# A change to a kernel

A Trainium2 kernel in Tile. Each change is traced through the code before it is run; then its result is given, and at the end why.

## The inputs

The reference program's inputs, by name, type and shape:

~~~text
L0_attn_x: float32 [2, 2048, 512]
L0_attn_Wq: float32 [512, 2048]
L0_attn_Wk: float32 [512, 2048]
L0_attn_Wv: float32 [512, 2048]
L0_attn_Wa: float32 [512, 16]
L0_attn_ba: float32 [16]
L0_attn_Wb: float32 [512, 16]
L0_attn_bb: float32 [16]
L0_attn_Wg: float32 [512, 2048]
L0_attn_Wo: float32 [2048, 512]
L0_attn_qcw: float32 [2048, 4]
L0_attn_qcb: float32 [2048]
L0_attn_kcw: float32 [2048, 4]
L0_attn_kcb: float32 [2048]
L0_attn_vcw: float32 [2048, 4]
L0_attn_vcb: float32 [2048]
L0_attn_ln_w: float32 [128]
L0_attn_ln_b: float32 [128]
L0_ffn_topk_idx: int32 [2, 256, 4]
L0_ffn_topk_weight: float32 [2, 256, 4]
L0_ffn_gate_weight: float32 [16, 352, 512]
L0_ffn_up_weight: float32 [16, 352, 512]
L0_ffn_down_weight: float32 [16, 512, 352]
~~~

## The kernel

This version passes the check below.

~~~python
from contextlib import ExitStack
import concourse.bass as bass
import concourse.tile as tile
from concourse import mybir
from concourse._compat import with_exitstack
F32 = mybir.dt.float32
I32 = mybir.dt.int32
AF = mybir.ActivationFunctionType
ALU = mybir.AluOpType
PSUM = bass.MemoryType.PSUM
DRAM = bass.MemoryType.DRAM
P = 128
NB, T, HID = 2, 2048, 512
H, D, KS = 16, 128, 4
C = 128
NC = T // C
BLK = 512
NBK = T // BLK
CB = BLK // C
NKT = HID // P
HG = 2
NP = H // HG
NHC = HG * NC
Q = 32
NQ = C // Q
NE, FI, TOPK, NFT = 16, 352, 4, 512
FT = [(0, 128), (128, 128), (256, 96)]
FC = NFT // P
NT = NFT * TOPK // P + NE - 1
EW = 2 * NKT * FI + len(FT) * HID
EPS = 1e-5
DW = C + 1
K_ID, K_LE, K_LT, K_GT, K_ONE, K_NEG, K_COL, K_ROW = range(8)
N_CONST = 8
@with_exitstack
def block_kernel(ctx, tc, x, wq, wk, wv, wg, wo, wa, wb, ba, bb, par, consts,
                 topk_idx, topk_w, ew, out):
    nc = tc.nc
    cp = ctx.enter_context(tc.tile_pool(name="const", bufs=1))
    dp = ctx.enter_context(tc.tile_pool(name="spill", bufs=1, space=DRAM))
    ps_p = ctx.enter_context(tc.tile_pool(name="ps_p", bufs=2, space=PSUM))
    ps_l = ctx.enter_context(tc.tile_pool(name="ps_l", bufs=3, space=PSUM))
    ps_c = ctx.enter_context(tc.tile_pool(name="ps_c", bufs=2, space=PSUM))
    ps_o = ctx.enter_context(tc.tile_pool(name="ps_o", bufs=1, space=PSUM))
    def bank(pool, tag):
        return pool.tile([P, 512], F32, tag=tag, name=tag)
    cst = cp.tile([P, N_CONST, P], F32)
    nc.sync.dma_start(out=cst, in_=consts.rearrange("p (n j) -> p n j", j=P))
    ident = cst[:, K_ID, :]
    def over(m, *dims):
        a = cst[:, m, :]
        return bass.AP(a.tensor, a.offset, [a.ap[0], *[(0, d) for d in dims], a.ap[1]])
    prm = cp.tile([P, 3 * H * (KS + 1) + 2], F32)
    nc.sync.dma_start(out=prm, in_=par)
    def tap(p, h, j):
        o = (p * H + h) * KS + j
        return prm[:, o:o + 1]
    def cbias(p, h):
        o = 3 * H * KS + p * H + h
        return prm[:, o:o + 1]
    lnh = cp.tile([P, 2], F32)
    nc.vector.tensor_scalar(lnh, prm[:, 3 * H * (KS + 1):], 0.5, None, ALU.mult)
    mhalf = cp.tile([P, 4], F32)
    nc.vector.memset(mhalf, -0.5)
    keep = cp.tile([P, 2], F32)
    nc.vector.memset(keep, 0.0)
    for i in range(NQ):
        nc.vector.memset(keep[i * Q:(i + 1) * Q, i % 2:i % 2 + 1], 1.0)
    gtot = [cp.tile([P, NC, H], F32, tag=f"gtot{b}", name=f"gtot{b}") for b in range(NB)]
    gd0 = [cp.tile([P, NC, H], F32, tag=f"gd0{b}", name=f"gd0{b}") for b in range(NB)]
    gd1 = [cp.tile([P, NC, H], F32, tag=f"gd1{b}", name=f"gd1{b}") for b in range(NB)]
    lbc = [cp.tile([P, NC, H], F32, tag=f"lbc{b}", name=f"lbc{b}") for b in range(NB)]
    tw = cp.tile([P, FC * TOPK], F32)
    pos = cp.tile([P, FC * TOPK], I32)
    halo = [[cp.tile([P, KS - 1], F32, tag=f"halo{p}{h}", name=f"halo{p}{h}") for h in range(HG)]
            for p in range(3)]
    xT_d = dp.tile([NBK, P, NKT * BLK], F32, name="xT_d")
    rows_d = [dp.tile([2, H, T], F32, name=f"rows_d{b}") for b in range(NB)]
    dec_d = [[[dp.tile([P, CB * HG * DW], F32, name=f"dec_d{b}_{p}_{k}") for k in range(NBK)]
              for p in range(NP)] for b in range(NB)]
    oT_d = [[dp.tile([P, H, C], F32, name=f"oT_d{b}_{c}") for c in range(NC)] for b in range(NB)]
    y_d = dp.tile([NT * P, HID], F32, name="y_d")
    xn_d = dp.tile([NFT, HID], F32, name="xn_d")
    k_d = [[dp.tile([HG, P, BLK], F32, name=f"k_d{u}_{k}") for k in range(NBK)]
           for u in range(NB * NP)]
    aT_d = [dp.tile([P, NHC, C], F32, name=f"aT_d{u}") for u in range(NB * NP)]
    X_d = [dp.tile([2, HG, NQ, NC, Q * Q], F32, name=f"X_d{u}") for u in range(NB * NP)]
    xp = ctx.enter_context(tc.tile_pool(name="xT", bufs=1))
    ap = ctx.enter_context(tc.tile_pool(name="first", bufs=1))
    cvp = ctx.enter_context(tc.tile_pool(name="conv", bufs=3))
    xT = {}
    def conv_silu(ps, p, h0, h, blk, dst):
        raw = cvp.tile([P, KS - 1 + BLK], F32, tag="raw", name="raw")
        if blk == 0:
            nc.gpsimd.memset(raw[:, 0:KS - 1], 0.0)
        else:
            nc.gpsimd.tensor_copy(raw[:, 0:KS - 1], halo[p][h])
        nc.scalar.copy(raw[:, KS - 1:], ps)
        if blk < NBK - 1:
            nc.gpsimd.tensor_copy(halo[p][h], raw[:, BLK:])
        cv = cvp.tile([P, BLK], F32, tag="cv", name="cv")
        nc.scalar.activation(cv, ps, AF.Identity, bias=cbias(p, h0 + h), scale=tap(p, h0 + h, KS - 1))
        for j in range(KS - 2, -1, -1):
            nc.vector.scalar_tensor_tensor(
                cv, raw[:, j:j + BLK], tap(p, h0 + h, j), cv, ALU.mult, ALU.add)
        nc.scalar.activation(dst, cv, AF.Silu)
    def load_w(pool, tag, w, h0, name):
        t = pool.tile([P, NKT, HG * D], F32, tag=tag, name=name, bufs=1)
        nc.sync.dma_start(out=t, in_=w[:, h0 * D:(h0 + HG) * D].rearrange("(k p) f -> p k f", p=P))
        return t
    def proj(w, h, xt):
        ps = bank(ps_p, "p")
        for k in range(NKT):
            nc.tensor.matmul(ps, lhsT=w[:, k, h * D:(h + 1) * D], rhs=xt[:, k, :],
                             start=(k == 0), stop=(k == NKT - 1))
        return ps
    wks = {}
    def load_wk(u):
        if u < NB * NP and u not in wks:
            wks[u] = load_w(ap, "wk", wk, u % NP * HG, f"wk{u}")
    def keys(u, xts):
        b, hp = divmod(u, NP)
        h0 = hp * HG
        load_wk(u)
        w = wks[u]
        for blk in range(NBK):
            xt = xts(b, blk)
            for h in range(HG):
                dec = ap.tile([P, CB, DW], F32, tag="decA", name="decA", bufs=2)
                nc.sync.dma_start(
                    out=dec, in_=dec_d[b][hp][blk][:, h * CB * DW:(h + 1) * CB * DW]
                    .rearrange("p (c j) -> p c j", c=CB))
                ps = proj(w, h, xt)
                kt = ap.tile([P, BLK], F32, tag="kf", name="kf", bufs=2)
                conv_silu(ps, 1, h0, h, blk, kt)
                if (blk, h) == (NBK - 1, HG - 1):
                    load_wk(u + 1)
                nc.sync.dma_start(out=k_d[u][blk][h], in_=kt)
                yield
                pk = bank(ps_p, "p")
                for c in range(CB):
                    a = kt[:, c * C:(c + 1) * C]
                    nc.tensor.matmul(pk[:, c * C:(c + 1) * C], lhsT=a, rhs=a, start=True, stop=True)
                aT = ap.tile([P, CB, C], F32, tag="aTf", name="aTf", bufs=2)
                nc.vector.scalar_tensor_tensor(
                    aT, pk.rearrange("p (c j) -> p c j", c=CB), -1.0 / D, dec[:, :, 0:C],
                    ALU.mult, ALU.mult)
                o = h * NC + blk * CB
                nc.sync.dma_start(out=aT_d[u][:, o:o + CB, :], in_=aT)
                yield
    def inverses(u):
        Y = ap.tile([P, Q, Q], F32, tag="Y", name="Y")
        for h in range(HG):
            for g in range(NQ):
                o = (h * NQ + g) * NC
                nc.sync.dma_start(
                    out=Y[o:o + NC], in_=aT_d[u][g * Q:(g + 1) * Q, h * NC:(h + 1) * NC,
                                                 g * Q:(g + 1) * Q].rearrange("j c i -> c j i"))
        mark = yield
        for j in range(1, Q - 1):
            n = Q - 1 - j
            t = ap.tile([P, (Q // 2) * (Q // 2)], F32, tag="t", name="t")
            if mark is not None:
                nc.gpsimd.tensor_copy(t[:, 0:1], mark)
            t = t[:, 0:n * j].rearrange("p (c i) -> p c i", i=n)
            col, row = Y[:, 0:j, j:j + 1], Y[:, j:j + 1, j + 1:]
            nc.gpsimd.tensor_tensor(
                t, bass.AP(col.tensor, col.offset, [col.ap[0], (Q, j), (0, n)]),
                bass.AP(row.tensor, row.offset, [row.ap[0], (0, j), (1, n)]), ALU.mult)
            nc.gpsimd.tensor_tensor(Y[:, 0:j, j + 1:], Y[:, 0:j, j + 1:], t, ALU.add)
            if j < Q - 2:
                mark = yield
        diag = Y[:, 0, 0:1]
        nc.gpsimd.memset(bass.AP(diag.tensor, diag.offset, [diag.ap[0], (Q + 1, Q)]), 1.0)
        X = ap.tile([P, Q, Q], F32, tag="X", name="X")
        nc.gpsimd.tensor_copy(X, Y.rearrange("p j i -> p i j"))
        for s, t in enumerate((X, Y)):
            nc.sync.dma_start(out=X_d[u][s].rearrange("h g c e -> (h g c) e"),
                              in_=t.rearrange("p i j -> p (i j)"))
        yield
    def load_xT(tag, name, blk):
        t = xp.tile([P, NKT, BLK], F32, tag=tag, name=name, bufs=NBK if tag == "xT" else 1)
        nc.sync.dma_start(out=t, in_=xT_d[blk].rearrange("p (k t) -> p k t", k=NKT))
        return t
    def get_xT(b, blk):
        if (b, blk) not in xT:
            xT[b, blk] = load_xT("xT", f"xT{b}_{blk}", blk)
        return xT[b, blk]
    def ahead(b, blk):
        return load_xT("xA", "xA", blk)
    def dec_unit(pool, b, hp, blk, lbc):
        h0 = hp * HG
        row = pool.tile([P, HG, BLK], F32, tag="row", name="row")
        nc.sync.dma_start(
            out=row, in_=rows_d[b][0, h0:h0 + HG, blk * BLK:(blk + 1) * BLK].partition_broadcast(P))
        dec = pool.tile([P, HG * CB, DW], F32, tag="dec", name="dec")
        nc.gpsimd.memset(dec[:, :, 0:1], 0.0)
        rows = row.rearrange("p h (c j) -> p (h c) j", c=CB)
        nc.vector.tensor_tensor(rows, rows, over(K_NEG, HG * CB), ALU.add)
        for h in range(HG):
            for c in range(CB):
                ci = blk * CB + c
                nc.scalar.activation(dec[:, h * CB + c, 1:], row[:, h, c * C:(c + 1) * C], AF.Exp,
                                     bias=lbc[:, ci, h0 + h:h0 + h + 1])
        nc.sync.dma_start(out=dec_d[b][hp][blk], in_=dec.rearrange("p c j -> p (c j)"))
    with ExitStack() as es:
        pre = es.enter_context(tc.tile_pool(name="pre", bufs=1))
        wab = pre.tile([P, NKT, 2 * H], F32, tag="wab", name="wab")
        nc.sync.dma_start(out=wab[:, :, 0:H], in_=wa.rearrange("(k p) h -> p k h", p=P))
        nc.sync.dma_start(out=wab[:, :, H:], in_=wb.rearrange("(k p) h -> p k h", p=P))
        bab = pre.tile([P, 2 * H], F32, tag="bab", name="bab")
        nc.sync.dma_start(out=bab[:, 0:H], in_=ba.partition_broadcast(P))
        nc.sync.dma_start(out=bab[:, H:], in_=bb.partition_broadcast(P))
        beta = [pre.tile([P, NC, H], F32, tag=f"beta{b}", name=f"beta{b}") for b in range(NB)]
        np_ = es.enter_context(tc.tile_pool(name="norm", bufs=2))
        def norm(b):
            psg = bank(ps_l, "l")
            for g in range(NBK):
                xin = [np_.tile([P, HID], F32, tag="xin", name="xin", bufs=5) for _ in range(CB)]
                for i in range(CB):
                    c = g * CB + i
                    nc.sync.dma_start(out=xin[i], in_=x[b, c * C:(c + 1) * C, :])
                mv = np_.tile([P, CB, 2], F32, tag="mv", name="mv")
                for i in range(CB):
                    st = np_.tile([P, 6], F32, tag="st", name="st")
                    nc.vector.bn_stats(st, xin[i])
                    nc.vector.bn_aggr(mv[:, i, :], st)
                ve = np_.tile([P, CB], F32, tag="ve", name="ve")
                nc.vector.tensor_scalar(ve, mv[:, :, 1], EPS, None, ALU.add)
                rs = np_.tile([P, CB], F32, tag="rs", name="rs")
                nc.gpsimd.tensor_tensor(rs, ve, mhalf[:, 0:CB], ALU.pow)
                if b == 0:
                    xt = xT[b, g] = xp.tile(
                        [P, NKT, BLK], F32, tag="xT", name=f"xT{b}_{g}", bufs=NBK)
                else:
                    xt = np_.tile([P, NKT, BLK], F32, tag="xt", name="xt", bufs=1)
                for i in range(CB):
                    c, ts = g * CB + i, slice(i * C, (i + 1) * C)
                    xn = np_.tile([P, HID], F32, tag="xn", name="xn")
                    nc.vector.tensor_scalar(
                        xn, xin[i], mv[:, i, 0:1], rs[:, i:i + 1], ALU.subtract, ALU.mult)
                    if b == 0 and c < FC:
                        nc.sync.dma_start(out=xn_d[c * C:(c + 1) * C, :], in_=xn)
                    pt = bank(ps_c, "c")
                    for k in range(NKT):
                        nc.tensor.transpose(pt[:, k * P:(k + 1) * P], xn[:, k * P:(k + 1) * P], ident)
                    nc.scalar.copy(xt[:, :, ts], pt.rearrange("p (k t) -> p k t", k=NKT))
                    for k in range(NKT):
                        nc.tensor.matmul(
                            psg[:, c * 2 * H:(c + 1) * 2 * H], lhsT=xt[:, k, ts],
                            rhs=wab[:, k, :], start=(k == 0), stop=(k == NKT - 1))
                    yield
                if b > 0:
                    nc.sync.dma_start(out=xT_d[g].rearrange("p (k t) -> p k t", k=NKT), in_=xt)
            z = np_.tile([P, NC, 2 * H], F32, tag="z", name="z", bufs=1)
            nc.vector.tensor_tensor(
                z, psg.rearrange("p (c h) -> p c h", c=NC),
                bass.AP(bab.tensor, bab.offset, [bab.ap[0], (0, NC), bab.ap[1]]), ALU.add)
            az = np_.tile([P, NC, 2 * H], F32, tag="az", name="az", bufs=1)
            nc.vector.scalar_tensor_tensor(az, z, -1.0, z, ALU.mult, ALU.max)
            ez = np_.tile([P, NC, 2 * H], F32, tag="ez", name="ez", bufs=1)
            nc.scalar.activation(ez, az, AF.Exp, scale=-1.0)
            lg = np_.tile([P, NC, 2 * H], F32, tag="lg", name="lg", bufs=1)
            nc.scalar.activation(lg, ez, AF.Ln, bias=1.0)
            la = np_.tile([P, NC, H], F32, tag="la", name="la")
            nc.vector.scalar_tensor_tensor(la, z[:, :, 0:H], 0.0, lg[:, :, 0:H], ALU.min, ALU.subtract)
            nc.vector.scalar_tensor_tensor(
                lbc[b], z[:, :, H:], 0.0, lg[:, :, H:], ALU.min, ALU.subtract)
            den = np_.tile([P, NC, H], F32, tag="den", name="den")
            nc.vector.tensor_scalar(den, ez[:, :, H:], 1.0, None, ALU.add)
            nc.vector.reciprocal(den, den)
            nc.vector.scalar_tensor_tensor(beta[b], z[:, :, H:], 0.0, ez[:, :, H:], ALU.is_ge, ALU.max)
            nc.vector.tensor_tensor(beta[b], beta[b], den, ALU.mult)
            yield
            laf = la.rearrange("p c h -> p (c h)")
            two = np_.tile([P, 2, H, NC], F32, tag="two", name="two", bufs=1)
            for name, m in (("in", K_LE), ("ex", K_LT), ("sf", K_GT), ("to", K_ONE)):
                pc = bank(ps_c, "c")
                nc.tensor.matmul(pc[:, 0:NC * H], lhsT=cst[:, m, :], rhs=laf, start=True, stop=True)
                s = pc[:, 0:NC * H].rearrange("p (c h) -> p c h", c=NC)
                if name == "in":
                    nc.vector.tensor_tensor(lbc[b], lbc[b], s, ALU.subtract)
                    nc.vector.tensor_copy(two[:, 0].rearrange("p h c -> p c h"), s)
                    nc.scalar.activation(two[:, 1].rearrange("p h c -> p c h"), s, AF.Exp)
                elif name == "to":
                    nc.scalar.activation(gtot[b], s, AF.Exp)
                elif name == "ex":
                    nc.scalar.activation(gd0[b], s, AF.Exp)
                    nc.vector.tensor_scalar(gd0[b], gd0[b], -(D ** -0.5), None, ALU.mult)
                else:
                    sf = np_.tile([P, NC, H], F32, tag="sf", name="sf")
                    nc.scalar.activation(sf, s, AF.Exp)
                    nc.vector.scalar_tensor_tensor(
                        gd1[b], sf, D ** -0.5, beta[b], ALU.mult, ALU.mult)
            twof = two.rearrange("p s h c -> p (s h c)")
            for s in range(2):
                pt = bank(ps_c, "c")
                rt = np_.tile([P, 2, C], F32, tag="rt", name="rt", bufs=1)
                for i in range(2):
                    o = (2 * s + i) * P
                    nc.tensor.transpose(pt[:, i * C:(i + 1) * C], twof[:, o:o + P], ident)
                nc.scalar.copy(rt, pt[:, 0:2 * C].rearrange("p (i t) -> p i t", i=2))
                for i in range(2):
                    nc.sync.dma_start(
                        out=rows_d[b][s, 8 * i:8 * (i + 1), :].rearrange("h (c t) -> (h c) t", c=NC),
                        in_=rt[:, i, :])
            yield
        def drain(*gens):
            for g in gens:
                for _ in g:
                    pass
        mp = es.enter_context(tc.tile_pool(name="moe", bufs=2))
        rt = route(nc, bank, ps_l, mp, cst, topk_idx, topk_w, tw, pos)
        drain(norm(0))
        ex = experts(nc, bank, ps_p, ps_l, mp, ident, rt, xn_d, y_d, ew)
        def others():
            for hp in range(2):
                for blk in range(NBK):
                    dec_unit(np_, 0, hp, blk, lbc[0])
                    yield
            for _ in norm(1):
                yield
            for b, hp in [(0, hp) for hp in range(2, NP)] + [(1, hp) for hp in range(2)]:
                for blk in range(NBK):
                    dec_unit(np_, b, hp, blk, lbc[b])
                    yield
        ot = others()
        def firsts():
            for u in range(2):
                for _ in keys(u, get_xT):
                    yield
                if u == 0:
                    drain(inverses(0))
                    yield
        f0 = firsts()
        for i in range(6):
            next(ot)
        for i, _ in enumerate(ex):
            next(ot, None)
            if i % 2:
                next(f0, None)
        drain(ot, f0)
    def bcast(a, n):
        return bass.AP(a.tensor, a.offset, [*a.ap, (0, n)])
    def v3(t):
        return t.rearrange("p (h j) -> p h j", h=HG)
    HW = HG * D
    def recurrence(b):
        with ExitStack() as es:
            bp = es.enter_context(tc.tile_pool(name=f"blk{b}", bufs=2, reuse_waits="tile"))
            k2 = es.enter_context(tc.tile_pool(name=f"chunk{b}", bufs=2, reuse_waits="tile"))
            ops = [{k: k2.tile([P, CB, C], F32, tag=f"{k}{i}", name=f"{k}{b}_{i}", bufs=1)
                    for k in ("a32", "ilo", "ihi", "top", "bot", "a64")} for i in range(2)]
            invs = [k2.tile([P, HG, C], F32, tag=f"inv{i}", name=f"inv{b}_{i}", bufs=1) for i in range(4)]
            for t in [*ops[0].values(), *ops[1].values(), *invs]:
                nc.gpsimd.memset(t, 0.0)
            blocks = [(b * NP + hp, blk) for hp in range(NP) for blk in range(NBK)]
            WS = (("wq", wq), ("wv", wv), ("wg", wg))
            ws, have, found, state, outs, mark = {}, {}, {}, {}, {}, {}
            def projection(n):
                u, blk = blocks[n]
                h0 = (u % NP) * HG
                if u not in ws:
                    ws[u] = [load_w(bp, tag, w, h0, f"{tag}{u}") for tag, w in WS]
                w = ws[u]
                decs, vs, gs = [], [], []
                for h in range(HG):
                    dec = bp.tile([P, CB, DW], F32, tag="decB", name="decB", bufs=4)
                    nc.sync.dma_start(
                        out=dec, in_=dec_d[b][u % NP][blk][:, h * CB * DW:(h + 1) * CB * DW]
                        .rearrange("p (c j) -> p c j", c=CB))
                    decs.append(dec)
                gin = bp.tile([P, HG, BLK], F32, tag="gin", name="gin", bufs=1)
                nc.sync.dma_start(
                    out=gin,
                    in_=rows_d[b][1, h0:h0 + HG, blk * BLK:(blk + 1) * BLK].partition_broadcast(P))
                kt = bp.tile([P, HG, BLK], F32, tag="k", name="k")
                nc.sync.dma_start(out=kt, in_=k_d[u][blk].rearrange("h p t -> p h t"))
                op = ops[n % 2]
                for h in range(HG):
                    hc = slice(h * NC + blk * CB, h * NC + (blk + 1) * CB)
                    cc = slice(blk * CB, (blk + 1) * CB)
                    def put(k, row, a, q=Q):
                        nc.sync.dma_start(out=op[k][row:row + q, :, row:row + q], in_=a)
                    def block(form, g):
                        return X_d[u][form, h, g, cc, :].rearrange("c (i j) -> i c j", j=Q)
                    for pr in range(2):
                        lo, hi, row = 2 * pr, 2 * pr + 1, 64 * h + Q * (1 - pr)
                        put("a32", row, aT_d[u][lo * Q:hi * Q, hc, hi * Q:(hi + 1) * Q])
                        put("ilo", row, block(0, lo))
                        put("ihi", row, block(1, hi))
                    for g in range(2):
                        put("top", 64 * h + Q * g, block(0, g))
                        put("bot", 64 * h + Q * g, block(1, 2 + g))
                    put("a64", 64 * h, aT_d[u][0:64, hc, 64:C], 64)
                qt = bp.tile([P, HG, BLK], F32, tag="q", name="q")
                qg = bp.tile([P, HG, BLK], F32, tag="qg", name="qg")
                for h in range(HG):
                    ps = proj(w[0], h, get_xT(b, blk))
                    conv_silu(ps, 0, h0, h, blk, qt[:, h, :])
                    yield
                    ps = proj(w[1], h, get_xT(b, blk))
                    v = bp.tile([P, BLK], F32, tag="v", name="v", bufs=4)
                    conv_silu(ps, 2, h0, h, blk, v)
                    vs.append(v)
                    yield
                nc.gpsimd.tensor_tensor(qg, qt, gin, ALU.mult)
                for h in range(HG):
                    ps = proj(w[2], h, get_xT(b, blk))
                    g = bp.tile([P, BLK], F32, tag="g", name="g", bufs=4)
                    nc.scalar.activation(g, ps, AF.Tanh, scale=0.5)
                    gs.append(g)
                    yield
                if blk == NBK - 1 and n + 1 < len(blocks):
                    h2 = (u + 1) % NP * HG
                    ws[u + 1] = [load_w(bp, tag, w, h2, f"{tag}{u + 1}") for tag, w in WS]
                have[n] = (decs, kt, op, qt, qg, vs, gs)
            def before(n, c):
                u, blk = blocks[n]
                hs = slice((u % NP) * HG, (u % NP) * HG + HG)
                decs, kt, op, qt, _, vs, _ = have[n]
                ci, cs = blk * CB + c, slice(c * C, (c + 1) * C)
                inv = invs[(n * CB + c) % len(invs)]
                for g in range(2):
                    nc.sync.dma_start(
                        out=inv[g * Q:(g + 1) * Q, :, g * Q:(g + 1) * Q],
                        in_=X_d[u][1, :, g, ci, :].rearrange("h (j i) -> j h i", i=Q))
                px = bank(ps_l, "l")
                nc.tensor.matmul(px[:, 0:C], lhsT=op["a32"][:, c, :], rhs=op["ilo"][:, c, :],
                                 start=True, stop=True)
                xs = k2.tile([P, C], F32, tag="xs", name="xs")
                nc.vector.tensor_copy(xs, px[:, 0:C])
                pk = bank(ps_l, "l")
                for h in range(HG):
                    nc.tensor.matmul(pk[:, h * C:(h + 1) * C], lhsT=kt[:, h, cs], rhs=qt[:, h, cs],
                                     start=True, stop=True)
                pT = k2.tile([P, HG, C], F32, tag="pT", name="pT", bufs=3)
                for h in range(HG):
                    nc.vector.scalar_tensor_tensor(
                        pT[:, h, :], pk[:, h * C:(h + 1) * C], D ** -0.5, decs[h][:, c, 1:],
                        ALU.mult, ALU.mult)
                yield
                pkv = bank(ps_l, "l")
                for h in range(HG):
                    nc.tensor.transpose(pkv[:, h * D:(h + 1) * D], kt[:, h, cs], ident)
                    nc.tensor.transpose(pkv[:, HW + h * D:HW + (h + 1) * D], vs[h][:, cs], ident)
                kv = k2.tile([P, 2, HG, D], F32, tag="kv", name="kv")
                nc.scalar.copy(kv.rearrange("p s h j -> p (s h j)"), pkv)
                kg = k2.tile([P, HG, D], F32, tag="kg", name="kg", bufs=3)
                nc.gpsimd.tensor_tensor(kg, kv[:, 0], bcast(gd1[b][:, ci, hs], D), ALU.mult)
                mark["kg"] = kg[:, 0, 0:1]
                yield
                top, bot = op["top"][:, c, :], op["bot"][:, c, :]
                def half(a, i):
                    return a.rearrange("p (h j) -> p h j", h=HG)[:, :, i * Q:(i + 1) * Q]
                pz = bank(ps_l, "l")
                nc.tensor.matmul(pz[:, 0:C], lhsT=op["ihi"][:, c, :], rhs=xs, start=True, stop=True)
                nc.tensor.matmul(pz[:, C:2 * C], lhsT=xs, rhs=op["ihi"][:, c, :], start=True, stop=True)
                nc.vector.scalar_tensor_tensor(
                    half(top, 0), half(top, 0), keep[:, 0:1], half(pz[:, 0:C], 1), ALU.mult, ALU.add)
                nc.vector.scalar_tensor_tensor(
                    half(bot, 1), half(bot, 1), keep[:, 1:2], half(pz[:, C:2 * C], 0), ALU.mult, ALU.add)
                for h in range(HG):
                    r = 64 * h + Q
                    nc.vector.tensor_copy(inv[0:Q, h, Q:2 * Q], pz[r:r + Q, C + r:C + r + Q])
                yield
                px = bank(ps_l, "l")
                nc.tensor.matmul(px[:, 0:C], lhsT=op["a64"][:, c, :], rhs=top, start=True, stop=True)
                xs = k2.tile([P, C], F32, tag="xs", name="xs")
                nc.vector.tensor_copy(xs, px[:, 0:C])
                for h in range(HG):
                    r = slice(64 * h, 64 * h + 64)
                    nc.scalar.copy(inv[64:C, h, 64:C], bot[r, r])
                yield
                pz = bank(ps_l, "l")
                nc.tensor.matmul(pz[:, 0:C], lhsT=xs, rhs=bot, start=True, stop=True)
                for h in range(HG):
                    r = slice(64 * h, 64 * h + 64)
                    nc.scalar.copy(inv[0:64, h, 64:C], pz[r, r])
                yield
                found[n, c] = (pT, kv, kg, inv)
            def after(n, c):
                u, blk = blocks[n]
                h0 = (u % NP) * HG
                _, kt, _, _, qg, _, gs = have[n]
                pT, kv, kg, inv = found.pop((n, c))
                ci, cs = blk * CB + c, slice(c * C, (c + 1) * C)
                S = state.get(u)
                if S is None:
                    r = kv[:, 1]
                else:
                    pq = bank(ps_c, "c")
                    for h in range(HG):
                        nc.tensor.matmul(pq[:, h * D:(h + 1) * D], lhsT=kt[:, h, cs], rhs=S[:, h, :],
                                         start=True, stop=True)
                    r = k2.tile([P, HG, D], F32, tag="r", name="r")
                    for h in range(HG):
                        nc.vector.scalar_tensor_tensor(
                            r[:, h, :], pq[:, h * D:(h + 1) * D], gd0[b][:, ci, h0 + h:h0 + h + 1],
                            kv[:, 1, h, :], ALU.mult, ALU.add)
                yield
                pw = bank(ps_c, "c")
                for h in range(HG):
                    nc.tensor.matmul(pw[:, h * D:(h + 1) * D], lhsT=inv[:, h, :], rhs=r[:, h, :],
                                     start=True, stop=True)
                w = k2.tile([P, HG, D], F32, tag="w", name="w")
                nc.scalar.copy(w, v3(pw[:, 0:HW]))
                mark["w"] = w[:, 0, 0:1]
                yield
                pss = bank(ps_c, "c")
                for h in range(HG):
                    nc.tensor.matmul(pss[:, h * D:(h + 1) * D], lhsT=kg[:, h, :], rhs=w[:, h, :],
                                     start=True, stop=True)
                S2 = k2.tile([P, HG, D], F32, tag="S", name="S")
                if S is None:
                    nc.vector.tensor_copy(S2, v3(pss[:, 0:HW]))
                else:
                    for h in range(HG):
                        nc.vector.scalar_tensor_tensor(
                            S2[:, h, :], S[:, h, :], gtot[b][:, ci, h0 + h:h0 + h + 1],
                            pss[:, h * D:(h + 1) * D], ALU.mult, ALU.add)
                state[u] = S2
                po = bank(ps_o, "o")
                for h in range(HG):
                    nc.tensor.matmul(po[:, h * D:(h + 1) * D], lhsT=pT[:, h, :], rhs=w[:, h, :],
                                     start=True, stop=S is None)
                    if S is not None:
                        nc.tensor.matmul(po[:, h * D:(h + 1) * D], lhsT=qg[:, h, cs], rhs=S[:, h, :],
                                         start=False, stop=True)
                yield
                mv = k2.tile([P, HG, 2], F32, tag="mv", name="mv")
                for h in range(HG):
                    st = k2.tile([P, 6], F32, tag="st", name="st")
                    nc.vector.bn_stats(st, po[:, h * D:(h + 1) * D])
                    nc.vector.bn_aggr(mv[:, h, :], st)
                rs = k2.tile([P, HG], F32, tag="rs", name="rs")
                nc.vector.tensor_scalar(rs, mv[:, :, 1], EPS, None, ALU.add)
                nc.gpsimd.tensor_tensor(rs, rs, mhalf[:, 0:HG], ALU.pow)
                mark["rs"] = rs[:, 0:1]
                outs[n, c] = (po, mv, rs)
                yield
            def output(n, c):
                u, blk = blocks[n]
                h0, ci, cs = (u % NP) * HG, blk * CB + c, slice(c * C, (c + 1) * C)
                gs = have[n][-1]
                po, mv, rs = outs.pop((n, c))
                o = k2.tile([P, HG, D], F32, tag="o", name="o")
                for h in range(HG):
                    nc.vector.tensor_scalar(o[:, h, :], po[:, h * D:(h + 1) * D], mv[:, h, 0:1],
                                            rs[:, h:h + 1], ALU.subtract, ALU.mult)
                yield
                pt = bank(ps_c, "c")
                for h in range(HG):
                    nc.tensor.transpose(pt[:, h * C:(h + 1) * C], o[:, h, :], ident)
                oT = k2.tile([P, HG, C], F32, tag="oT", name="oT")
                nc.scalar.activation(oT, v3(pt[:, 0:HW]), AF.Identity, bias=lnh[:, 1:2], scale=lnh[:, 0:1])
                for h in range(HG):
                    nc.vector.scalar_tensor_tensor(
                        oT[:, h, :], gs[h][:, cs], 1.0, oT[:, h, :], ALU.add, ALU.mult)
                nc.sync.dma_start(out=oT_d[b][ci][:, h0:h0 + HG, :], in_=oT)
                yield
            def step(g):
                next(g, None)
            def give(g, name):
                try:
                    g.send(mark.pop(name, None))
                except StopIteration:
                    pass
            for _ in projection(0):
                pass
            steps = [(n, c) for n in range(len(blocks)) for c in range(CB)]
            none = iter(())
            nxt = ks = none
            inv = None
            for m, at in enumerate([*steps, None, None]):
                a = before(*at) if at else none
                z = after(*steps[m - 1]) if 0 < m <= len(steps) else none
                y = output(*steps[m - 2]) if m > 1 else none
                mark.clear()
                if at:
                    n, c = at
                    u, blk = blocks[n]
                    ci = blk * CB + c
                    if c == 0:
                        for _ in nxt:
                            pass
                        nxt = projection(n + 1) if n + 1 < len(blocks) else none
                        if blk == 0:
                            for _ in ks:
                                pass
                            if u + 2 < NB * NP:
                                ks = keys(u + 2, get_xT if (u + 2) // NP == b else ahead)
                            inv = inverses(u + 1) if u + 1 < NB * NP else None
                            if inv:
                                next(inv)
                for tick in range(6):
                    if tick == 0:
                        step(y)
                    step(a)
                    step(z)
                    if tick == 2:
                        step(y)
                    if tick in (1, 4):
                        step(nxt)
                    if tick in (0, 3):
                        step(ks)
                    if inv and at and ci > 0:
                        if tick == 1:
                            give(inv, "kg")
                        elif tick == 2:
                            give(inv, "w")
                        elif tick == 5:
                            give(inv, "rs")
                for g in (a, z, y):
                    for _ in g:
                        pass
            for _ in ks:
                pass
    def final(b, rest=()):
        with tc.tile_pool(name=f"final{b}", bufs=2, reuse_waits="tile") as fp:
            rest = rest and rest(fp)
            wos = []
            for h in range(H):
                t = fp.tile([P, HID], F32, tag=f"wo{h}", name=f"wo{b}_{h}", bufs=1)
                nc.sync.dma_start(out=t, in_=wo[h * D:(h + 1) * D, :])
                wos.append(t)
            for c in range(NC):
                oT = fp.tile([P, H, C], F32, tag="oTf", name="oTf", bufs=3)
                nc.sync.dma_start(out=oT, in_=oT_d[b][c])
                xin = fp.tile([P, HID], F32, tag="xf", name="xf")
                nc.sync.dma_start(out=xin, in_=x[b, c * C:(c + 1) * C, :])
                if b == 0 and c < FC:
                    for j in range(c * TOPK, (c + 1) * TOPK):
                        yk = fp.tile([P, HID], F32, tag="mf", name="mf", bufs=4)
                        nc.gpsimd.indirect_dma_start(
                            yk, None, y_d, bass.IndirectOffsetOnAxis(ap=pos[:, j:j + 1], axis=0))
                        nc.vector.scalar_tensor_tensor(xin, yk, tw[:, j:j + 1], xin, ALU.mult, ALU.add)
                py = bank(ps_p, "p")
                for h in range(H):
                    nc.tensor.matmul(py, lhsT=oT[:, h, :], rhs=wos[h], start=(h == 0), stop=(h == H - 1))
                nc.vector.tensor_tensor(xin, py, xin, ALU.add)
                nc.sync.dma_start(out=out[b, c * C:(c + 1) * C, :], in_=xin)
                for _ in range(2 if rest else 0):
                    next(rest, None)
    def decays(pool):
        for hp in range(2, NP):
            for blk in range(NBK):
                dec_unit(pool, 1, hp, blk, lbc[1])
                yield
    recurrence(0)
    final(0, decays)
    recurrence(1)
    final(1)
def route(nc, bank, ps, mp, cst, topk_idx, topk_w, tw, pos):
    n = FC * TOPK
    def small(tag, cols, dt=F32):
        return mp.tile([P, cols], dt, tag=tag, name=tag, bufs=1)
    idx = small("idx", n, I32)
    nc.sync.dma_start(out=idx.rearrange("p (c k) -> p c k", c=FC),
                      in_=topk_idx.rearrange("(c p) k -> p c k", p=P))
    nc.sync.dma_start(out=tw.rearrange("p (c k) -> p c k", c=FC),
                      in_=topk_w.rearrange("(c p) k -> p c k", p=P))
    idf = small("idf", n)
    nc.vector.tensor_copy(idf, idx)
    ones = small("ones", n)
    nc.vector.memset(ones, 1.0)
    sel = small("sel", n * NE)
    sel3 = sel.rearrange("p (n e) -> p n e", e=NE)
    for e in range(NE):
        nc.vector.scalar_tensor_tensor(sel3[:, :, e], idf, float(e), ones, ALU.is_equal, ALU.mult)
    pr = bank(ps, "l")
    nc.tensor.matmul(pr[:, 0:n * NE], lhsT=cst[:, K_LT, :], rhs=sel, start=True, stop=False)
    for i in range(1, n):
        nc.tensor.matmul(pr[:, i * NE:n * NE], lhsT=cst[:, K_ONE, :], rhs=sel[:, 0:(n - i) * NE],
                         start=False, stop=i == n - 1)
    pc = bank(ps, "l")
    for i in range(n):
        nc.tensor.matmul(pc[:, 0:NE], lhsT=cst[:, K_ONE, :], rhs=sel[:, i * NE:(i + 1) * NE],
                         start=i == 0, stop=i == n - 1)
    cnt = small("cnt", NE)
    nc.vector.tensor_copy(cnt, pc[:, 0:NE])
    tiles = small("tiles", NE)
    nc.vector.memset(tiles, 0.0)
    for i in range(n):
        nc.vector.scalar_tensor_tensor(tiles, cnt, float(i * P), tiles, ALU.is_gt, ALU.add)
    ends = tiles
    for i in range(4):
        t = small(f"ends{i}", NE)
        nc.vector.tensor_copy(t, ends)
        nc.vector.tensor_tensor(t[:, 2 ** i:], ends[:, 2 ** i:], ends[:, 0:NE - 2 ** i], ALU.add)
        ends = t
    base = small("base", NE)
    nc.vector.tensor_tensor(base, ends, tiles, ALU.subtract)
    nc.vector.tensor_scalar(base, base, float(P), None, ALU.mult)
    at = small("at", n * NE)
    at3 = at.rearrange("p (n e) -> p n e", e=NE)
    nc.vector.tensor_tensor(
        at3, pr[:, 0:n * NE].rearrange("p (n e) -> p n e", e=NE),
        bass.AP(base.tensor, base.offset, [base.ap[0], (0, n), base.ap[1]]), ALU.add)
    nc.vector.tensor_tensor(at, at, sel, ALU.mult)
    posf = small("posf", n)
    nc.vector.tensor_reduce(posf, at3, mybir.AxisListType.X, ALU.add)
    nc.vector.tensor_copy(pos, posf)
    te = small("te", NT)
    nc.vector.memset(te, 0.0)
    for e in range(NE):
        nc.vector.scalar_tensor_tensor(te, cst[:, K_COL, 0:NT], ends[:, e:e + 1], te, ALU.is_ge, ALU.add)
    nc.vector.tensor_scalar(te, te, float(NE - 1), float(P), ALU.min, ALU.mult)
    nc.vector.tensor_scalar(te, te, cst[:, K_ROW, 0:1], None, ALU.add)
    wrow = small("wrow", NT, I32)
    nc.vector.tensor_copy(wrow, te)
    tokf = small("tokf", FC)
    for c in range(FC):
        nc.vector.tensor_scalar(tokf[:, c:c + 1], cst[:, K_ROW, 0:1], float(c * P), None, ALU.add)
    first = small("first", NT + 1)
    nc.vector.tensor_scalar(first, cst[:, K_COL, 0:NT + 1], float(P), None, ALU.mult)
    ge = small("ge", n * (NT + 1)).rearrange("p (n i) -> p n i", n=n)
    for i in range(n):
        nc.vector.tensor_scalar(ge[:, i, :], first, posf[:, i:i + 1], None, ALU.is_le)
    nth = small("nth", n)
    nc.vector.tensor_reduce(nth, ge, mybir.AxisListType.X, ALU.add)
    nc.vector.tensor_scalar(nth, nth, -1.0, -float(P), ALU.add, ALU.mult)
    nc.vector.tensor_tensor(nth, nth, posf, ALU.add)
    hot = small("hot", n * NT).rearrange("p (n i) -> p n i", n=n)
    nc.vector.tensor_tensor(hot, ge[:, :, 0:NT], ge[:, :, 1:], ALU.subtract)
    for c in range(FC):
        h = hot[:, c * TOPK:(c + 1) * TOPK, :]
        nc.vector.tensor_scalar(h, h, tokf[:, c:c + 1], None, ALU.mult)
    pt = bank(ps, "l")
    for i in range(n):
        place = mp.tile([P, P], F32, tag="place", name="place")
        nc.vector.tensor_scalar(place, cst[:, K_COL, :], nth[:, i:i + 1], None, ALU.is_equal)
        nc.tensor.matmul(pt[:, 0:NT], lhsT=place, rhs=hot[:, i, :], start=i == 0, stop=i == n - 1)
    trow = small("trow", NT, I32)
    nc.vector.tensor_copy(trow, pt[:, 0:NT])
    return wrow, trow
def experts(nc, bank, ps_p, ps_m, mp, ident, rt, xn_d, y_d, ew):
    wrow, trow = rt
    for i in range(NT):
        w = mp.tile([P, EW], F32, tag="w", name="w")
        nc.gpsimd.indirect_dma_start(
            w, None, ew, bass.IndirectOffsetOnAxis(ap=wrow[:, i:i + 1], axis=0))
        xg = mp.tile([P, HID], F32, tag="xg", name="xg")
        nc.gpsimd.indirect_dma_start(
            xg, None, xn_d, bass.IndirectOffsetOnAxis(ap=trow[:, i:i + 1], axis=0))
        gw = w[:, 0:NKT * FI].rearrange("p (k i) -> p k i", k=NKT)
        uw = w[:, NKT * FI:2 * NKT * FI].rearrange("p (k i) -> p k i", k=NKT)
        dw = w[:, 2 * NKT * FI:].rearrange("p (k o) -> p k o", k=len(FT))
        pt = bank(ps_m, "l")
        for k in range(NKT):
            nc.tensor.transpose(pt[:, k * P:(k + 1) * P], xg[:, k * P:(k + 1) * P], ident)
        xt = mp.tile([P, NKT, P], F32, tag="xgT", name="xgT")
        nc.vector.tensor_copy(xt, pt.rearrange("p (k t) -> p k t", k=NKT))
        pg = bank(ps_p, "p").rearrange("p (f t) -> p f t", t=P)
        pu = bank(ps_p, "p").rearrange("p (f t) -> p f t", t=P)
        for wt, ps in ((gw, pg), (uw, pu)):
            for f, (f0, fn) in enumerate(FT):
                for k in range(NKT):
                    nc.tensor.matmul(ps[:fn, f, :], lhsT=wt[:, k, f0:f0 + fn], rhs=xt[:, k, :],
                                     start=(k == 0), stop=(k == NKT - 1))
        sg = mp.tile([P, len(FT), P], F32, tag="sg", name="sg", bufs=1)
        act = mp.tile([P, len(FT), P], F32, tag="act", name="act")
        for f, n, m in ((0, 2, P), (2, 1, FT[2][1])):
            nc.scalar.activation(sg[:m, f:f + n, :], pg[:m, f:f + n, :], AF.Silu)
            nc.vector.tensor_tensor(act[:m, f:f + n, :], sg[:m, f:f + n, :], pu[:m, f:f + n, :], ALU.mult)
        yield
        pd = bank(ps_m, "l")
        for f, (f0, fn) in enumerate(FT):
            nc.tensor.matmul(pd, lhsT=act[:fn, f, :], rhs=dw[:fn, f, :],
                             start=(f == 0), stop=(f == len(FT) - 1))
        y = mp.tile([P, HID], F32, tag="y", name="y")
        nc.scalar.copy(y, pd)
        nc.sync.dma_start(out=y_d[i * P:(i + 1) * P, :], in_=y)
        yield
def _constants():
    import numpy as np
    i = np.arange(P)
    row, col = i[:, None], i[None, :]
    m = np.zeros((N_CONST, P, P), np.float32)
    m[K_ID] = row == col
    m[K_LE] = row <= col
    m[K_LT] = row < col
    m[K_GT] = row > col
    m[K_ONE] = 1.0
    m[K_COL] = col
    m[K_ROW] = row
    m[K_NEG] = np.where(row <= col, 0.0, -1e30)
    return np.ascontiguousarray(m.transpose(1, 0, 2)).reshape(P, N_CONST * P)
def _expert_weights(f):
    import numpy as np
    down = np.zeros((NE, len(FT) * P, HID), np.float32)
    down[:, :FI] = f["down_weight"].transpose(0, 2, 1)
    parts = [f["gate_weight"].transpose(0, 2, 1), f["up_weight"].transpose(0, 2, 1), down]
    rows = [a.reshape(NE, -1, P, a.shape[2]).transpose(0, 2, 1, 3).reshape(NE * P, -1) for a in parts]
    return np.concatenate(rows, axis=1)
def kernel(**inputs):
    import numpy as np
    import concourse.bacc as bacc
    from concourse.bass_utils import run_bass_kernel_spmd
    a = {k: np.asarray(v) for k, v in inputs.items()}
    g = {k[len("L0_attn_"):]: v for k, v in a.items() if k.startswith("L0_attn_")}
    f = {k[len("L0_ffn_"):]: v for k, v in a.items() if k.startswith("L0_ffn_")}
    taps = [g[n + "cw"].reshape(H, P, KS).transpose(1, 0, 2).reshape(P, H * KS) for n in "qkv"]
    biases = [g[n + "cb"].reshape(H, P).T for n in "qkv"]
    par = np.concatenate([*taps, *biases, g["ln_w"][:, None], g["ln_b"][:, None]], axis=1)
    arrays = {
        "x": g["x"], "wq": g["Wq"], "wk": g["Wk"], "wv": g["Wv"], "wg": g["Wg"], "wo": g["Wo"],
        "wa": g["Wa"], "wb": g["Wb"], "ba": g["ba"], "bb": g["bb"], "par": par, "consts": _constants(),
        "topk_idx": f["topk_idx"].reshape(NFT, TOPK), "topk_w": f["topk_weight"].reshape(NFT, TOPK),
        "ew": _expert_weights(f),
    }
    arrays = {f"in_{k}": np.ascontiguousarray(v) for k, v in arrays.items()}
    nc = bacc.Bacc("TRN2", target_bir_lowering=False, num_devices=1)
    args = [nc.dram_tensor(k, v.shape, mybir.dt.from_np(v.dtype), kind="ExternalInput").ap()
            for k, v in arrays.items()]
    args.append(nc.dram_tensor("out", (NB, T, HID), F32, kind="ExternalOutput").ap())
    with tile.TileContext(nc) as tc:
        block_kernel(tc, *args)
    r = run_bass_kernel_spmd(nc, [arrays], core_ids=[0])
    return r.results[0]["out"]
~~~

## The check

Each version is built for the chip and then run in the instruction-level simulator with its race detector on. The run must end, and the outputs must be finite and agree with the reference within bounds. A version can fail by a data race, a semaphore race, a deadlock, NaN or inf, wrong values, a read of memory that it has not written, or a refusal by the build. The simulator fills memory that was never written with NaN and refuses most reads of bytes that still belong to an earlier tile. Tile gives a tile its slot at its first write; tiles of one tag take their slots in the order in which the code first writes them, while other ready work may be reordered; a deadlock over slots is found when the kernel is built.

## Change 1, to the kernel above

~~~diff
--- before.py
+++ after.py
@@ -29,6 +29,7 @@
 NT = NFT * TOPK // P + NE - 1
 EW = 2 * NKT * FI + len(FT) * HID
 EPS = 1e-5
+AHEAD = {**{u: u + 4 for u in range(NP - 4)}, **{u: u + 2 for u in range(NP - 2, NB * NP - 2)}}
 DW = C + 1
 K_ID, K_LE, K_LT, K_GT, K_ONE, K_NEG, K_COL, K_ROW = range(8)
 N_CONST = 8
@@ -326,7 +327,7 @@
                     yield
         ot = others()
         def firsts():
-            for u in range(2):
+            for u in range(4):
                 for _ in keys(u, get_xT):
                     yield
                 if u == 0:
@@ -337,8 +338,7 @@
             next(ot)
         for i, _ in enumerate(ex):
             next(ot, None)
-            if i % 2:
-                next(f0, None)
+            next(f0, None)
         drain(ot, f0)
     def bcast(a, n):
         return bass.AP(a.tensor, a.offset, [*a.ap, (0, n)])
@@ -588,8 +588,8 @@
                         if blk == 0:
                             for _ in ks:
                                 pass
-                            if u + 2 < NB * NP:
-                                ks = keys(u + 2, get_xT if (u + 2) // NP == b else ahead)
+                            if u in AHEAD:
+                                ks = keys(AHEAD[u], get_xT if AHEAD[u] // NP == b else ahead)
                             inv = inverses(u + 1) if u + 1 < NB * NP else None
                             if inv:
                                 next(inv)
@@ -705,8 +705,7 @@
     nc.vector.memset(te, 0.0)
     for e in range(NE):
         nc.vector.scalar_tensor_tensor(te, cst[:, K_COL, 0:NT], ends[:, e:e + 1], te, ALU.is_ge, ALU.add)
-    nc.vector.tensor_scalar(te, te, float(NE - 1), float(P), ALU.min, ALU.mult)
-    nc.vector.tensor_scalar(te, te, cst[:, K_ROW, 0:1], None, ALU.add)
+    nc.vector.tensor_scalar(te, te, float(P), cst[:, K_ROW, 0:1], ALU.mult, ALU.add)
     wrow = small("wrow", NT, I32)
     nc.vector.tensor_copy(wrow, te)
     tokf = small("tokf", FC)
@@ -739,7 +738,8 @@
     for i in range(NT):
         w = mp.tile([P, EW], F32, tag="w", name="w")
         nc.gpsimd.indirect_dma_start(
-            w, None, ew, bass.IndirectOffsetOnAxis(ap=wrow[:, i:i + 1], axis=0))
+            w, None, ew, bass.IndirectOffsetOnAxis(ap=wrow[:, i:i + 1], axis=0),
+            bounds_check=NE * P - 1, oob_is_err=False)
         xg = mp.tile([P, HID], F32, tag="xg", name="xg")
         nc.gpsimd.indirect_dma_start(
             xg, None, xn_d, bass.IndirectOffsetOnAxis(ap=trow[:, i:i + 1], axis=0))
~~~

### Trace

1. The hunks, in the diff's order.
- `AHEAD` is a new dict over unit numbers, built from `NP` and `NB`.
- `firsts()` runs `keys(u, get_xT)` for u = 0..3 instead of 0..1. It touches tags `wk`, `decA`, `kf`, `aTf`, `raw`, `cv`, the `ps_p` banks, `halo[1]`, `k_d` and `aT_d`.
- The loop over `ex` advances `f0` on every trip, not on every second one.
- In `recurrence`, `keys(AHEAD[u], ...)` replaces `keys(u + 2, ...)`.
- In `route`, `te` loses its clamp `min(.., NE - 1)`. One `tensor_scalar` now does mult by an immediate and add by a [P,1] pointer.
- The `experts` gather into `w` gains `bounds_check=NE * P - 1, oob_is_err=False`.

2. Does `AHEAD` cover every unit exactly once? NP = 8 and NB*NP = 16. `range(NP - 4)` gives 0→4, 1→5, 2→6, 3→7. `range(6, 14)` gives 6→8 up to 13→15. `firsts` covers 0..3. The union is 0..15 with no repeat. At u = 4, 5, 14 and 15 no generator is made, and `for _ in ks` meets an exhausted one. The dict and `firsts` together cover every unit.

3. Are keys ready before `inverses(u + 1)` and `projection` read them? `inverses(1)` at u=0, `inverses(2)` at u=1 and `inverses(3)` at u=2 read `aT_d[1..3]`, all traced by `drain(ot, f0)`. `keys(4)` starts at u=0 and is drained at u=1, blk 0, and `inverses(4)` is made at u=3. `keys(7)` starts at u=3 and is drained at u=4. `inverses(7)` is made at u=6. `keys(8)` starts at u=6; at u=7 `for _ in ks` drains it before `inv = inverses(8)` is built. Later units keep the distance of two. `projection(n + 1)` crosses to the next unit only after that unit's inverse has been stepped, as the unchanged `inv` schedule sets it. Closed.

4. Does `keys(2)` read `dec_d[0][2]` before `dec_unit` writes it? `ot` has had 6 nexts before the loop, and at trip i it has had 7+i. Its pieces are nexts 1..8 for hp 0, 1; 16+2 yields of `norm(1)` as nexts 9..26; and 32 dec units as nexts 27..58, of which hp 2 is 27..30 and hp 3 is 31..34. `ex` yields 2*31 = 62 times. In `f0`, `keys(0)` takes nexts 1..16 (4 blocks, 2 heads, 2 yields), `inverses(0)` the 17th, `keys(1)` 18..33, `keys(2)` 34..49 and `keys(3)` from 50.
- Trip 0: `keys(0)` reads hp 0 blk 0 with 7 units traced. Fine.
- Trip 17: `keys(1)` reads hp 1, with 24 nexts done. Fine.
- Trip 33: `keys(2)` reads hp 2 blk 0 with 40 nexts done, and next 27 wrote it.
- Trip 49: `keys(3)` reads hp 3 with 56 done.
The last nexts of `keys(3)` fall in `drain(ot, f0)`. All reads follow their writes in the trace.

5. Which `xT` does each key unit use? Units 0..7 use `get_xT(0, blk)`, whose tiles `norm(0)` fills. For u = 6, 7 in `recurrence(0)`, `AHEAD[u] // NP` is 1 and b is 0, so `ahead` loads from `xT_d`, which `norm(1)` wrote. In `recurrence(1)`, `get_xT(1, blk)` is chosen. `dec_d[1][2]` for `keys(10)` at u=8 comes from `decays`, which has 24 yields against 32 nexts in `final(0)`. Closed.

6. Can slots lock? Tag `wk` has one slot. `load_wk(u + 1)` follows the last `proj` of unit u. `keys(3)` loads `wk4`, which `keys(4)` finds in `wks`, and `keys(7)` loads `wk8`, held until u=6. No other tile wants that slot between. The `ps_p` tag has two banks. The `experts` pair `pg`, `pu` is read out before its first `yield`, and `keys` ends its use of each bank before yielding. `halo[1]` is used by one `keys` at a time, because `firsts` is sequential and `ks` is drained. No new tag or size arises, so no space sum is needed.

7. Is the fused `tensor_scalar` legal and equal? `te` is fp32 in SBUF and the scalars are 128.0 and `cst[:, K_ROW, 0:1]`, an fp32 [P,1]. By the Trainium skill's VectorE page a scalar operand is an fp32 immediate or a per-partition [P,1]. Values up to 16*128+127 = 2175 are exact. Legal and exact, but the range has changed.

8. What are the values now? `te` counts experts with `ends[e] <= i`, from 0 to 16. For tile i at or past `ends[15]` all 16 terms hold, so `te` = 16 and `wrow` = 2048 + row, that is 2048..2175. The bound is 16*128 - 1 = 2047. Every one of the 128 indices of such a tile is out of bounds, and with `oob_is_err=False` none is an error. `ew` has 2048 rows, so nothing outside it is read.

9. Do such tiles occur? The tile total is the sum of ceil(count/128) over 16 experts with counts summing to 2048. It is at least 16, and it reaches NT = 31 only in an extreme split, such as fifteen experts each one past a multiple of 128. A spread selection gives roughly 24, so about the last seven trips are unused. The inputs are not printed, but at least one unused tile is nearly certain.

10. What does an unused trip read? `w = mp.tile([P, EW], F32, tag="w", name="w")` is a fresh tile each trip, in a pool with `bufs=2`. Its only writer is the gather, which now skips all 128 rows. For i = 30 the slot holds bytes that `w` of trip 28 or an earlier one put there. Then `nc.tensor.matmul(ps[:fn, f, :], lhsT=wt[:, k, f0:f0 + fn], ...)` reads `gw` and `uw`, and the second stage reads `dw`. No `memset` precedes them, and no condition skips the matmuls.

11. Would the values alone do harm? The stale weights are finite, since in-bounds trips 0 and 1 filled both slots: total tiles are at least 16. `trow` for an unused tile sums zeros and gives row 0 of `xn_d`. `y` goes to `y_d[i * P:(i + 1) * P, :]`, and `pos` points only to rows below `ends[15]*128`, so `final` never gathers it. The output would be right and free of NaN.

12. The remaining question is the check's rule on ownership. The bytes of the new `w` were last written under an earlier tile, and the check refuses a read of bytes that still belong to one. A DMA that skips a row leaves its bytes untouched. If the simulator counts a skipped row as written, the kernel passes. The Trainium skill does not say, and no printed line shows it. By the stated rule the read is refused.

13. Weighing: the schedule changes all close, the riskiest being `keys(2)` against `dec_unit(np_, 0, 2, ...)`, which next 27 of `ot` settles before trip 33. The one fault left is the first matmul of the first unused expert tile, which reads weights that its own tile never received. It depends on routing, not on scheduling. The forecast is a refused stale read, with the uncertainty in how a skipped row is counted.

Verdict before the run: it reads memory that it has not written, or goes out of bounds (chance of passing: 36 in 100).

### Result

The version passed the check. It also gave the right result on a Trainium2 chip.

## Why change 1 passed

A near version produced NaN or inf:

~~~text
NonfiniteError: dec_d0_2_0_113 has 66048 nan elements, 100%
~~~

From that version to this one:

~~~diff
--- before.py
+++ after.py
@@ -340,5 +340,4 @@
             next(ot, None)
             next(f0, None)
-            next(f0, None)
         drain(ot, f0)
     def bcast(a, n):
~~~

The easiest place to break is the pace of `f0` against `ot`. `keys(2)` loads `dec_d[0][2][0]`, which only `dec_unit(np_, 0, 2, ...)` writes, and Tile can order a read only after a write the code has already traced. In `others()`, nexts 1 to 8 are units for hp 0 and 1, 9 to 26 are `norm(1)`, and 27 writes the hp 2, blk 0 tensor. Six nexts precede the loop, so that write falls in trip 20. The first next of `keys(2)` is number 34 of `f0`. With a single `next(f0, None)` it falls in trip 33, after 40 nexts of `ot`.

The near version had two such calls per trip. Next 34 then falls in trip 16, with only 23 nexts of `ot` done, four trips before the write. The message names `dec_d0_2_0` and 66048 NaN elements. That is 128 * 4 * 129, the one-head slice loaded first.

The rule comes from the code's trace order together with the check's NaN fill. The expert gather also holds: at least 16 tiles are used, so both `w` slots hold finite weights before any skipped gather. Rows of an unused tile go to parts of `y_d` that `pos` never names. The chip run also gave the right result.

The trace in hindsight. Step 12 went wrong. It admitted that no printed line shows how a skipped row is counted, then closed with "By the stated rule the read is refused". It assumed that a tile's ownership follows the bytes that land and not the gather issued to `w`. The pass shows no refusal; if unused tiles occurred, skipped rows did not leave `w` with its earlier owner, which is likely but not isolated by a run.

Step 9's "nearly certain" and "roughly 24" rest on routing inputs that are not printed; the code fixes only 16 to 31 tiles. Step 13 carried the error into the forecast. Step 11 had already shown from the code that the values do no harm: finite stale weights, `trow` equal to 0, and output rows never gathered.

Step 4 counted the `ot` and `f0` schedule correctly, and step 13 named the right riskiest read. The second concern, stale weights in an unused tile, is still in the passing version and is harmless to the output.

To carry over. When a change alters how often one generator is advanced against another, count on which trip each DRAM tile is first written and first read in trace order. For a gather that may skip rows, check that the slots already hold finite data and that no used output depends on the skipped rows.
